# A change to a kernel

A Trainium2 kernel in raw Bass. Each change is traced through the code before it is run; then its result is given, and at the end why.

## The inputs

The reference program's inputs, by name, type and shape:

~~~text
x: float32 [64, 128, 128]
adj: int32 [64, 128, 128]
L0_gnn_a0: float32 [128]
L0_gnn_a1: float32 [128]
L0_gnn_a2: float32 [128]
L0_gnn_a3: float32 [128]
L0_ffn_Wq_pk: float32 [128, 1024]
L0_ffn_pk_keys: float32 [2, 128, 8, 64]
L0_ffn_Wq: float32 [128, 1024]
L0_ffn_keys_table: float32 [131072, 128]
L0_ffn_values_table: float32 [131072, 128]
L0_ffn_Wo: float32 [1024, 128]
L1_gnn_gamma1: float32 [128]
L1_gnn_beta1: float32 [128]
L1_gnn_gamma2: float32 [128]
L1_gnn_beta2: float32 [128]
L1_gnn_W1: float32 [128, 512]
L1_gnn_b1: float32 [512]
L1_gnn_W2: float32 [512, 128]
L1_gnn_b2: float32 [128]
L1_ffn_W_fx: float32 [512, 128]
L1_ffn_b_fx: float32 [512]
L1_ffn_W_x: float32 [512, 128]
L1_ffn_b_x: float32 [512]
L1_ffn_W_slice: float32 [64, 64]
L1_ffn_b_slice: float32 [64]
L1_ffn_temperature: float32 [1, 8, 1, 1]
L1_ffn_hy_in_w: float32 [1168, 512]
L1_ffn_hy_conv_w: float32 [640, 3]
L1_ffn_hy_conv_b: float32 [640]
L1_ffn_hy_dt_bias: float32 [8]
L1_ffn_hy_A_log: float32 [8]
L1_ffn_hy_D: float32 [8]
L1_ffn_hy_fcD_w: float32 [8, 512]
L1_ffn_hy_norm_w: float32 [512]
L1_ffn_hy_out_w: float32 [512, 512]
L1_ffn_out_w: float32 [128, 512]
L1_ffn_out_b: float32 [128]
~~~

## The kernel

This version passes the check below. Parts that the changes do not touch are left out, as marked.

~~~python
from contextlib import ExitStack
import concourse.bass as bass
from concourse import mybir
F32 = mybir.dt.float32
I32 = mybir.dt.int32
U32 = mybir.dt.uint32
ALU = mybir.AluOpType
ACT = mybir.ActivationFunctionType
AX = mybir.AxisListType
B, T, D = 64, 128, 128
HEADS, DK = 8, 64
KEYS, TOPK = 128, 16
ROW = 2 * D
NK_HEAD = KEYS * KEYS
GH, GD = 8, 16
FF = 4 * D // 128
SH, SL, SP_ = 8, 64, 64
DI = SH * SP_
NS = 64
KC = DI // 128
PROJ = 2 * DI + 2 * NS + 2 * SH
XBC, DT = DI, 2 * DI + 2 * NS
EPS = 1e-5
LOWEST = -3.4028235e38
MASKED = -3.0e38
NEG_INF = -9000000000000000.0
SLOPE = 0.2
TEMP_MIN = 1e-6
LOG_MAX = 80.0
EXP_LN = "natural_log_exp_and_others"
RECTS = [(0, 1, 16), (1, 1, 8), (2, 2, 5), (4, 4, 3), (8, 8, 1)]
CAND = sum(r * c for _, r, c in RECTS)
GROUP = 4
GROUPS = TOPK // GROUP
RING = 8
G_LAG = 3
SLOTS = 2 * HEADS * GROUPS + G_LAG + 1
JUNK = 4
FINAL, FINAL_SLOTS = 36, 5
VECTOR_HEADS = (0, 4)
PARAMS = [
    ("a_cols", 4), ("wq", HEADS * D), ("wo", HEADS * D), ("gb_cols", 4), ("b1_cols", FF),
    ("g1_row", D), ("be1_row", D), ("b2_row", D), ("outb_row", D), ("w1", FF * 128), ("w2", FF * D),
    ("wfx", DI), ("bfx_row", DI), ("bslice_row", SL), ("temp_row", SH), ("inw", KC * PROJ),
# ... lines 45 to 47 left out
FACTORS = [("wqpk_t", 16 * D), ("keys_t", 16 * KEYS), ("wx", SH * D), ("bx", SH), ("wslice_t", SL)]
class Tiles:
    pass
def places(table):
    at, found = 0, {}
    for name, width in table:
        found[name] = (at, at + width)
        at += width
    return found, at
TENSOR_HEADS = tuple(h for h in range(HEADS) if h not in VECTOR_HEADS)
def groups_before(h, r):
    heads = VECTOR_HEADS if h in VECTOR_HEADS else TENSOR_HEADS
    return heads.index(h) * GROUPS + r
PARAM_AT, PARAM_COLS = places(PARAMS)
FACTOR_AT, FACTOR_COLS = places(FACTORS)
SIGNALS = """
load_done const_done fold_row fold_mm fold_out
vector_steps scalar_steps
hand_idx hand_w hand_h2T hand_kv hand_x3
a_x_in a_adj_in a_var a_rstd a_h a_hT_ps a_hT a_hTa a_scores a_alpha a_p a_pT_ps a_pT a_o a_h2
a_h2T_ps a_h2T a_sim_ps a_sims a_wdiff a_wexp
g_vec_used g_pe_used g_diag g_head_ps g_head
c_adj_in c_q_ps c_q c_k_ps c_k c_s_ps c_max c_p c_pn c_pT_ps c_pT c_o_ps c_o c_wo c_var c_rstd
c_n c_nT_ps c_nT c_qkv c_qm c_g_ps c_gsc c_gmax c_gp c_gpT_ps c_gpT c_go c_n2 c_n2T_ps c_y2T
c_hid_ps c_gelu c_mlp
d_var d_rstd d_u d_uT_ps d_uT d_l_ps d_z d_e d_fx_ps d_fx d_sw d_st_ps d_stn d_swT_ps d_swT
d_stT_ps d_stT d_z_ps d_x_ps d_dt_ps d_xp d_dta d_silz d_tap d_ln d_dtA d_conv d_dA d_ed
d_xc d_DA_ps d_G_ps d_Gs d_M d_xn_ps d_fd_ps d_xn d_y_ps d_yg d_rr d_ygn d_ygT_ps d_ygT d_ot_ps
d_obd d_R_ps d_R d_f_ps d_out d_stored
""".split()
class Chain:
    def __init__(self, engine, semaphore):
        self.engine, self.semaphore, self.n = engine, semaphore, 0
    def ready(self, behind=0):
        if self.n > behind:
            self.engine.wait_ge(self.semaphore, self.n - behind)
    def did(self, instruction):
        self.n += 1
        instruction.then_inc(self.semaphore, 1)
def over(ap, parts, rows, cols, dim):
    return ap.unsqueeze(dim).broadcast_to([parts, rows, cols])
def lay_out_memory(nc, ctx):
    def sb(name, shape, dtype=F32):
        return ctx.enter_context(nc.sbuf_tensor(name, shape, dtype))
# ... lines 92 to 94 left out
    m.ring = sb("ring", [128, RING, GROUP, ROW])
# ... lines 96 to 102 left out
    m.ident = sb("ident", [128, 128])
    m.causal = sb("causal", [128, 128])
    m.headmask = sb("headmask", [128, GH])
    m.identf = sb("identf", [64, 64])
    m.identb = sb("identb", [64, 64])
    m.identrep = sb("identrep", [64, SH, SL])
    m.ones = sb("ones", [64, 64])
    m.iota = sb("iota", [128, CAND])
    m.hoff = sb("hoff", [128, HEADS, TOPK])
    m.eps = sb("eps", [128, 1])
    m.one = sb("one", [128, 1])
    m.hand_a = sb("hand_a", [128, 2, 128])
    m.hand_g = sb("hand_g", [128, 2, 128])
# ... lines 116 to 119 left out
    m.w_g = sb("w_g", [128, HEADS * TOPK])
    m.kv_g = sb("kv_g", [128, HEADS, ROW])
# ... lines 122 to 130 left out
    m.ahT = sb("ahT", [128, 128])
    m.ahTa = sb("ahTa", [128, 4, 128])
# ... lines 133 to 143 left out
    m.fin = sb("fin", [128, HEADS, TOPK])
    m.pos = sb("pos", [128, 2, TOPK], U32)
    m.posf = sb("posf", [128, 2, TOPK])
    m.junk = sb("junk", [128, JUNK, CAND])
    m.chosen = sb("chosen", [128, HEADS, TOPK])
    m.wsum = sb("wsum", [128, HEADS])
    m.diag = sb("diag", [128, GROUP, 128])
    m.cadj = sb("cadj", [128, 128], I32)
    m.cbias = sb("cbias", [128, 128])
    m.cq = sb("cq", [128, HEADS, 128])
    m.ck = sb("ck", [128, HEADS, 128])
    m.catt = sb("catt", [128, HEADS, 128])
    m.cpT = sb("cpT", [128, HEADS, 128])
    m.coT = m.cq
    m.cnm = sb("cnm", [128, HEADS])
    m.csum = sb("csum", [128, HEADS])
    m.crs = sb("crs", [128, HEADS])
# ... lines 161 to 166 left out
    m.cnT = sb("cnT", [128, 128])
    m.cqkv = sb("cqkv", [128, 128])
    m.cqm = m.ck
# ... lines 170 to 179 left out
    m.dz = sb("dz", [128, SH, SL])
# ... lines 181 to 184 left out
    m.dstn = sb("dstn", [64, SH, SP_])
    m.dswT = sb("dswT", [128, KC, 128])
    m.dstT = sb("dstT", [128, KC, 64])
    m.dxp = sb("dxp", [128, 6, SL + 2])
    m.dxc = sb("dxc", [128, 6, SL])
    m.ddt = sb("ddt", [64, 2 * SH])
    m.ddtm = sb("ddtm", [64, 2 * SH])
    m.ddta = sb("ddta", [64, 2 * SH])
    m.ddA = sb("ddA", [64, 2 * SH])
    m.dsilz = sb("dsilz", [64, DI])
    m.ded = sb("ded", [64, 2, SH, SL])
    m.dL = sb("dL", [64, 2, SH, SL])
    m.dG = sb("dG", [64, SL])
    m.dMf = sb("dMf", [64, SH, SL + 1])
    m.dMb = sb("dMb", [64, SH, SL + 1])
    m.dxn = sb("dxn", [64, SH, SP_])
    m.dfd = sb("dfd", [64, SH])
    m.dyg = sb("dyg", [64, SH, SP_])
    m.dsq = m.ded[:, 0, :, :].rearrange("p h t -> p (h t)")
    m.dss = sb("dss", [64, 2])
    m.dygT = sb("dygT", [128, KC, 64])
    m.dobd = sb("dobd", [128, KC, 128])
    m.dR = sb("dR", [128, KC, 128])
    m.dout = m.dres
    for_name = lambda name: ctx.enter_context(nc.psum_tensor(name, [128, 512], F32))
    m.A0, m.A1, m.G0 = for_name("A0"), for_name("A1"), for_name("G0")
    m.C0, m.C1 = for_name("C0"), for_name("C1")
    m.D0, m.D1, m.D2 = for_name("D0"), for_name("D1"), for_name("D2")
    return m
def heads4(bank, n=128):
    return bank[:, 0:4 * n].rearrange("p (h n) -> p h n", h=4)
def set_up(nc, m, s, params, factors):
    with nc.Block(no_gpsimd_drain=True) as block:
        @block.sync
        def _(sp):
            sp.dma_start(m.factors, factors).then_inc(s["load_done"], 16)
            sp.dma_start(m.params[:, :], params).then_inc(s["load_done"], 16)
        @block.gpsimd
        def _(pool):
            def const(instruction, n=[0]):
                n[0] += 1
                instruction.then_inc(s["const_done"], 1)
                pool.wait_ge(s["const_done"], n[0])
# ... lines 228 to 247 left out
        def _(act):
            act.wait_ge(s["load_done"], 32)
            act.wait_ge(s["fold_mm"], 1)
            for c, bank in enumerate((m.A0, m.A1, m.C0, m.C1)):
                act.activation(m.wsim[:, 512 * c:512 * (c + 1)], bank[:, :], ACT.Copy).then_inc(s["scalar_steps"], 1)
            act.wait_ge(s["fold_row"], 1)
            act.activation(m.ea[:, :], m.ea[:, :], ACT.Exp).then_inc(s["scalar_steps"], 1)
# ... lines 255 to 271 left out
        def _(dve):
            chain = Chain(dve, s["vector_steps"])
            def step(instruction):
                chain.did(instruction)
                chain.ready()
            dve.wait_ge(s["load_done"], 32)
            dve.tensor_scalar(m.ea[:, :], m.p["alog_row"][0:64], LOG_MAX, None, ALU.min).then_inc(s["fold_row"], 1)
            dve.tensor_copy(m.sims[0:64, 0:SH, :], over(m.f["bx"], 64, SH, 128, 2)).then_inc(s["fold_out"], 1)
            step(dve.memset(m.eps[:, :], EPS))
            step(dve.memset(m.one[:, :], 1.0))
            step(dve.memset(m.ones[:, :], 1.0))
            step(dve.tensor_scalar(m.invt[:, :], m.p["temp_row"], TEMP_MIN, None, ALU.max))
            step(dve.reciprocal(m.invt[:, :], m.invt[:, :]))
            for k in range(KC):
                cols = m.p["hyout"][:, DI * k:DI * (k + 1)]
                step(dve.tensor_scalar(cols, cols, m.p["normw"][:, k:k + 1], None, ALU.mult))
            dve.wait_ge(s["const_done"], 2)
# ... lines 289 to 301 left out
def turn(nc, m, s, dram, a=None, g=None, c=None, d=None):
    do_a, do_g, do_c, do_d = a is not None, g is not None, c is not None, d is not None
    p = m.p
    def gathered_by(n):
        per_turn = HEADS * GROUPS // RING
        return (g * per_turn + n // RING + 1) * (16 * GROUP)
    c_at = {(9 * k) // 4: k for k in range(26)}
    d_at = {3 * k + 1: k for k in range(18)}
    with nc.Block(no_gpsimd_drain=True) as block:
        @block.sync
        def _(sp):
            if do_a:
                sp.dma_start(m.ax[:, :], dram["x"][a]).then_inc(s["a_x_in"], 16)
                sp.dma_start(m.aadj[:, :], dram["adj"][a]).then_inc(s["a_adj_in"], 16)
            if do_c:
                sp.dma_start(m.cadj[:, :], dram["adj"][c]).then_inc(s["c_adj_in"], 16)
            if do_d:
                sp.wait_ge(s["d_out"], 1)
                sp.dma_start(dram["out"][d], m.dout[:, :]).then_inc(s["d_stored"], 16)
                sp.wait_ge(s["d_stored"], 16)
# ... lines 322 to 339 left out
        def _(pe):
            def transpose(out, in_, n):
                return pe.transpose(out, in_, m.ident[0:n, 0:n])
            def stage_a(slot):
                if slot == 2:
                    pe.wait_ge(s["a_h"], 1)
                    transpose(m.A0[:, 0:128], m.ah[:, :], 128).then_inc(s["a_hT_ps"], 1)
                if slot == 3:
                    pe.wait_ge(s["a_hTa"], 1)
                    pe.matmul(m.A1[:, :], m.ahT[:, :], m.ahTa[:, :, :], start=True, stop=True).then_inc(s["a_scores"], 1)
                if slot == 5:
                    pe.wait_ge(s["a_p"], 1)
                    transpose(m.A0[:, 0:128], m.ap[:, :], 128).then_inc(s["a_pT_ps"], 1)
                if slot == 6:
                    pe.wait_ge(s["a_pT"], 1)
                    pe.matmul(m.A1[:, 0:128], m.apT[:, :], m.ah[:, :], start=True, stop=True).then_inc(s["a_o"], 1)
                if slot == 8:
                    pe.wait_ge(s["a_h2"], 1)
                    transpose(m.A0[:, 0:128], m.ah[:, :], 128).then_inc(s["a_h2T_ps"], 1)
                if 9 <= slot < 13:
                    k = slot - 9
                    pe.wait_ge(s["a_h2T"], 1)
                    if k >= 2:
                        pe.wait_ge(s["a_sims"], k - 1)
                    pe.matmul((m.A1, m.A0)[k % 2][:, :], m.hand_a[:, 1, :], m.wsim[:, 512 * k:512 * (k + 1)],
                              start=True, stop=True).then_inc(s["a_sim_ps"], 1)
            def stage_g(slot):
                n, second = divmod(slot - G_LAG, 2)
                if second or not 0 <= n < HEADS * GROUPS or n // GROUPS in VECTOR_HEADS:
                    return
                h, r = divmod(n, GROUPS)
                i = TENSOR_HEADS.index(h)
                pe.wait_ge(s["gathered"][n % RING], gathered_by(n))
                pe.wait_ge(s["g_diag"], groups_before(h, r) + 1)
                if r == 0 and i >= 2:
                    pe.wait_ge(s["g_head"], i - 1)
                for k in range(GROUP):
                    last = pe.matmul(m.G0[:, ROW * (i % 2):ROW * (i % 2 + 1)], m.diag[:, k, :], m.ring[:, n % RING, k, :],
                                     start=(r == 0 and k == 0), stop=(r == GROUPS - 1 and k == GROUP - 1))
                last.then_inc(s["g_pe_used"], 1)
            def stage_c(k):
                if k in (1, 2):
                    half = k - 1
                    pe.wait_ge(s["hand_h2T"], 1)
                    bank = heads4((m.C0, m.C1)[half])
                    for j in range(4):
                        h = 4 * half + j
                        last = pe.matmul(bank[:, j, :], p["wq"][:, D * h:D * (h + 1)], m.hand_c[:, 1, :],
                                         start=True, stop=True)
                    last.then_inc(s["c_q_ps"], 1)
                if k in (3, 4):
                    half = k - 3
                    pe.wait_ge(s["hand_kv"], 1)
                    pe.wait_ge(s["c_q"], half + 1)
                    bank = heads4((m.C0, m.C1)[half])
                    for j in range(4):
# ... lines 396 to 463 left out
            def stage_d(k):
# ... lines 465 to 490 left out
                if k == 7:
                    pe.wait_ge(s["d_stT"], 1)
                    pe.wait_ge(s["d_swT"], 1)
                    for j in range(KC):
                        last = pe.matmul(m.D2[0:64, :], m.dstT[:, j, :], inw[:, j, 0:DI],
                                         start=(j == 0), stop=(j == KC - 1))
                    last.then_inc(s["d_z_ps"], 1)
                    for j in range(KC):
                        last = pe.matmul(m.D0[0:64, 0:2 * SH], m.dstT[:, j, :], inw[:, j, DT:PROJ],
                                         start=(j == 0), stop=(j == KC - 1))
                    last.then_inc(s["d_dt_ps"], 1)
                    for q in range(6):
                        first = XBC + 128 * min(q, 4) + 64 * (q == 5)
                        rows = 128 if q < 4 else 64
                        for j in range(KC):
                            last = pe.matmul(m.D1[0:rows, 64 * q:64 * (q + 1)], inw[:, j, first:first + rows],
                                             m.dstT[:, j, :], start=(j == 0), stop=(j == KC - 1))
                    last.then_inc(s["d_x_ps"], 1)
                if k == 10:
                    pe.wait_ge(s["d_silz"], 1)
                    pe.wait_ge(s["d_ed"], 1)
                    pe.matmul(m.D1[0:64, :], m.ones[:, :], m.ded[:, 0, :, :], start=True, stop=True)
                    pe.matmul(m.D2[0:64, :], m.ones[:, :], m.ded[:, 1, :, :], start=True, stop=True)\
                        .then_inc(s["d_DA_ps"], 1)
                    pe.wait_ge(s["d_xc"], 1)
                    pe.matmul(m.D0[0:64, 0:SL], m.dxc[0:64, 4, :], m.dxc[0:64, 5, :], start=True, stop=True)\
                        .then_inc(s["d_G_ps"], 1)
                if k == 11:
                    pe.wait_ge(s["d_Gs"], 1)
                    fcd = p["fcd"].rearrange("p (k n) -> p k n", k=KC)
# ... lines 521 to 572 left out
        def _(act):
            steps = Chain(act, s["scalar_steps"])
            def copy(out, in_):
                return act.activation(out, in_, ACT.Copy)
            def rstd(out, mv, ready):
                steps.did(act.activation(out[:, 0:1], mv[:, 1:2], ACT.Ln, bias=m.eps[:, :]))
                steps.ready()
                act.activation(out[:, 1:2], out[:, 0:1], ACT.Exp, scale=-0.5).then_inc(ready, 1)
            def stage_a(slot):
                if slot == 1:
                    act.wait_ge(s["a_var"], 1)
                    rstd(m.arstd, m.amv, s["a_rstd"])
                if slot == 2:
                    act.wait_ge(s["a_hT_ps"], 1)
                    copy(m.ahT[:, :], m.A0[:, 0:128]).then_inc(s["a_hT"], 1)
                if slot == 4:
                    act.wait_ge(s["a_alpha"], 1)
                    act.activation(m.ap[:, :], m.alpha[:, :], ACT.Exp, bias=m.anm[:, 0:1],
                                   accum_out=m.anm[:, 1:2]).then_inc(s["a_p"], 1)
                if slot == 5:
                    act.wait_ge(s["a_pT_ps"], 1)
                    copy(m.apT[:, :], m.A0[:, 0:128]).then_inc(s["a_pT"], 1)
                if slot == 7:
                    act.wait_ge(s["a_var"], 2)
                    rstd(m.arstd, m.amv, s["a_rstd"])
                if slot == 8:
                    act.wait_ge(s["a_h2T_ps"], 1)
                    copy(m.hand_a[:, 1, :], m.A0[:, 0:128]).then_inc(s["a_h2T"], 1)
                if 9 <= slot < 13:
                    k = slot - 9
                    act.wait_ge(s["a_sim_ps"], k + 1)
                    copy(m.sims[:, 4 * k:4 * k + 4, :], heads4((m.A1, m.A0)[k % 2])).then_inc(s["a_sims"], 1)
                if slot == FINAL + HEADS // 2 * FINAL_SLOTS + 1:
                    act.wait_ge(s["a_wdiff"], 1)
                    act.activation(m.fin[:, :, :], m.fin[:, :, :], ACT.Exp).then_inc(s["a_wexp"], 1)
            def stage_g(slot):
                n, second = divmod(slot - G_LAG, 2)
                if not 0 <= n < HEADS * GROUPS or n // GROUPS in VECTOR_HEADS:
                    return
                h, r = divmod(n, GROUPS)
                before = groups_before(h, r)
                if not second:
                    if before == 0:
                        act.wait_ge(s["hand_w"], 1)
                    else:
                        act.wait_ge(s["g_pe_used"], before)
                    for k in range(GROUP):
                        at = h * TOPK + r * GROUP + k
                        last = act.activation(m.diag[:, k, :], m.ident[:, :], ACT.Copy, scale=m.w_g[:, at:at + 1])
                    last.then_inc(s["g_diag"], 1)
                elif r == GROUPS - 1:
                    act.wait_ge(s["g_pe_used"], before + 1)
                    if before < GROUPS and do_c:
                        act.wait_ge(s["hand_kv"], 1)
                    half = ROW * (TENSOR_HEADS.index(h) % 2)
                    copy(m.kv_g[:, h, :], m.G0[:, half:half + ROW]).then_inc(s["g_head"], 1)
            def exps(ready):
                for h in range(HEADS):
                    last = act.activation(m.catt[:, h, :], m.catt[:, h, :], ACT.Exp, bias=m.cnm[:, h:h + 1],
                                          accum_out=m.csum[:, h:h + 1])
                last.then_inc(ready, 1)
            def stage_c(k):
                for first, at, ready, out in ((1, s["c_q_ps"], s["c_q"], m.cq), (3, s["c_k_ps"], s["c_k"], m.ck),
                                              (8, s["c_pT_ps"], s["c_pT"], m.cpT), (10, s["c_o_ps"], s["c_o"], m.coT),
                                              (19, s["c_gpT_ps"], s["c_gpT"], m.cpT)):
                    if k in (first, first + 1):
                        half = k - first
                        act.wait_ge(at, half + 1)
                        copy(out[:, 4 * half:4 * half + 4, :], heads4((m.C0, m.C1)[half])).then_inc(ready, 1)
                if k == 7:
                    act.wait_ge(s["c_max"], 1)
                    exps(s["c_p"])
                if k in (13, 14):
                    act.wait_ge(s["c_var"], k - 12)
                    rstd(m.crstd, m.cmv, s["c_rstd"])
                if k == 15:
                    act.wait_ge(s["c_nT_ps"], 1)
                    act.activation(m.cnT[:, :], m.C1[:, 0:128], ACT.Identity, bias=p["gb_cols"][:, 1:2],
                                   scale=p["gb_cols"][:, 0:1]).then_inc(s["c_nT"], 1)
                if k == 18:
                    act.wait_ge(s["c_gmax"], 1)
                    exps(s["c_gp"])
                if k == 22:
                    act.wait_ge(s["c_var"], 3)
                    rstd(m.crstd, m.cmv, s["c_rstd"])
                if k == 23:
                    act.wait_ge(s["c_n2T_ps"], 1)
                    act.activation(m.cy2T[:, :], m.C1[:, 0:128], ACT.Identity, bias=p["gb_cols"][:, 3:4],
                                   scale=p["gb_cols"][:, 2:3]).then_inc(s["c_y2T"], 1)
                if k == 24:
                    act.wait_ge(s["c_hid_ps"], 1)
                    for f in range(FF):
                        last = act.activation(m.cgT[:, f, :], m.C0[:, 128 * f:128 * (f + 1)], ACT.Gelu,
                                              bias=p["b1_cols"][:, f:f + 1])
                    last.then_inc(s["c_gelu"], 1)
                    act.preload_act_table_set(EXP_LN)
            def stage_d(k):
# ... lines 670 to 683 left out
                if k == 7:
                    act.wait_ge(s["d_x_ps"], 1)
                    copy(m.dxp[:, 0:4, 2:SL + 2], heads4(m.D1, 64))
                    copy(m.dxp[0:64, 4:6, 2:SL + 2], m.D1[0:64, 256:384].rearrange("p (a b) -> p a b", a=2))\
                        .then_inc(s["d_xp"], 1)
                if k == 8:
                    act.wait_ge(s["d_dta"], 1)
                    steps.did(act.activation(m.ddta[:, :], m.ddta[:, :], ACT.Exp))
                    steps.ready()
                    act.activation(m.ddta[:, :], m.ddta[:, :], ACT.Ln, bias=m.one[0:64, :]).then_inc(s["d_ln"], 1)
                    act.wait_ge(s["d_xp"], 1)
                    for q in range(6):
                        rows = 128 if q < 4 else 64
                        last = act.activation(m.dxc[0:rows, q, :], m.dxp[0:rows, q, 2:SL + 2], ACT.Identity,
                                              bias=p["convb"][0:rows, q:q + 1],
                                              scale=p["convw"][0:rows, 3 * q + 2:3 * q + 3])
                    last.then_inc(s["d_tap"], 1)
                if k == 9:
                    act.wait_ge(s["d_dtA"], 1)
                    act.activation(m.ddA[:, :], m.ddA[:, :], ACT.Exp, scale=-1.0).then_inc(s["d_dA"], 1)
                    act.activation(m.dsilz[:, :], m.D2[0:64, :], ACT.Silu).then_inc(s["d_silz"], 1)
                    act.wait_ge(s["d_conv"], 1)
                    act.activation(m.dxc[:, :, :], m.dxc[:, :, :], ACT.Silu).then_inc(s["d_xc"], 1)
                    act.preload_act_table_set(EXP_LN)
                if k == 10:
                    act.wait_ge(s["d_G_ps"], 1)
                    copy(m.dG[:, :], m.D0[0:64, 0:SL]).then_inc(s["d_Gs"], 1)
                if k == 11:
                    act.wait_ge(s["d_xn_ps"], 1)
                    copy(m.dxn[:, :, :], m.D1[0:64, :].rearrange("p (h c) -> p h c", h=SH)).then_inc(s["d_xn"], 1)
                if k == 13:
                    act.wait_ge(s["d_yg"], 1)
                    steps.did(act.activation(m.dsq, m.dyg[:, :, :].rearrange("p h c -> p (h c)"), ACT.Square,
                                             accum_out=m.dss[:, 0:1]))
# ... lines 718 to 720 left out
                    steps.ready()
                    act.activation(m.dss[:, 0:1], m.dss[:, 1:2], ACT.Exp, scale=-0.5).then_inc(s["d_rr"], 1)
                if k == 14:
                    act.wait_ge(s["d_ygT_ps"], 1)
                    copy(m.dygT[:, :, :], heads4(m.D0, 64)).then_inc(s["d_ygT"], 1)
                if k == 15:
                    act.wait_ge(s["d_ot_ps"], 1)
# ... lines 728 to 730 left out
                if k == 16:
                    act.wait_ge(s["d_R_ps"], 1)
                    copy(m.dR[:, :, :], heads4(m.D2)).then_inc(s["d_R"], 1)
            act.preload_act_table_set(EXP_LN)
            if do_c:
                copy(m.kv_c[:, :, :], m.kv_g[:, :, :]).then_inc(s["hand_kv"], 1)
            for slot in range(SLOTS):
                if do_a:
                    stage_a(slot)
                if do_c and slot in c_at:
                    stage_c(c_at[slot])
                if do_d and slot in d_at:
                    stage_d(d_at[slot])
                if do_g:
                    stage_g(slot)
        @block.vector
        def _(dve):
            chain = Chain(dve, s["vector_steps"])
            def step(instruction):
                chain.did(instruction)
                chain.ready()
            def moments(x, stats, mv, ready):
                step(dve.bn_stats(stats, x))
                dve.bn_aggr(mv, stats).then_inc(ready, 1)
            def normalize(out, x, mv, rstd):
                return dve.tensor_scalar(out, x, mv[:, 0:1], rstd[:, 1:2], ALU.subtract, ALU.mult)
# ... lines 757 to 769 left out
            def pairs(out, first, second):
                at = 0
                for i0, rows, cols in RECTS:
                    o = out[:, :, at:at + rows * cols].rearrange("p h (i j) -> p h i j", i=rows)
                    x = first[:, :, i0:i0 + rows].unsqueeze(3).broadcast_to([128, HEADS, rows, cols])
                    y = second[:, :, 0:cols].unsqueeze(2).broadcast_to([128, HEADS, rows, cols])
                    if rows == 1:
                        o, x, y = o[:, :, 0, :], x[:, :, 0, :], y[:, :, 0, :]
                    if cols == 1:
                        o, x, y = o[:, :, :, 0], x[:, :, :, 0], y[:, :, :, 0]
                    chain.did(dve.tensor_tensor(o, x, y, ALU.add))
                    at += rows * cols
            def stage_a(slot):
                if slot == 0:
                    dve.wait_ge(s["a_x_in"], 16)
                    moments(m.ax[:, :], m.ast[:, :], m.amv[:, :], s["a_var"])
                if slot == 1:
                    dve.wait_ge(s["a_rstd"], 1)
                    normalize(m.ah[:, :], m.ax[:, :], m.amv, m.arstd).then_inc(s["a_h"], 1)
                    dve.wait_ge(s["a_adj_in"], 16)
                    for k in range(4):
                        dve.tensor_scalar(m.amask[:, k, :], m.aadj[:, :], float(k + 1), None, ALU.is_equal)
                    step(dve.memset(m.alpha[:, :], NEG_INF / SLOPE))
                if slot == 2:
                    dve.wait_ge(s["a_hT"], 1)
                    for k in range(4):
                        last = dve.tensor_scalar(m.ahTa[:, k, :], m.ahT[:, :], p["a_cols"][:, k:k + 1], None, ALU.mult)
                    last.then_inc(s["a_hTa"], 1)
                if slot == 3:
                    dve.wait_ge(s["a_scores"], 1)
                    for k in range(4):
                        step(dve.copy_predicated(m.alpha[:, :], m.amask[:, k, :], m.A1[:, 128 * k:128 * (k + 1)]))
                    step(dve.scalar_tensor_tensor(out=m.alpha[:, :], in0=m.alpha[:, :], scalar=SLOPE,
                                                  in1=m.alpha[:, :], op0=ALU.mult, op1=ALU.max))
                    dve.tensor_reduce(m.anm[:, 0:1], m.alpha[:, :], AX.X, ALU.max, negate=True).then_inc(s["a_alpha"], 1)
                if slot == 4:
                    dve.wait_ge(s["a_p"], 1)
                    step(dve.reciprocal(m.anm[:, 2:3], m.anm[:, 1:2]))
                if slot == 6:
                    dve.wait_ge(s["a_o"], 1)
                    step(dve.scalar_tensor_tensor(out=m.hand_a[:, 0, :], in0=m.A1[:, 0:128], scalar=m.anm[:, 2:3],
                                                  in1=m.ax[:, :], op0=ALU.mult, op1=ALU.add))
                    moments(m.hand_a[:, 0, :], m.ast[:, :], m.amv[:, :], s["a_var"])
                if slot == 7:
                    dve.wait_ge(s["a_rstd"], 2)
                    normalize(m.ah[:, :], m.hand_a[:, 0, :], m.amv, m.arstd).then_inc(s["a_h2"], 1)
                for i in range(0, 16, 2):
                    if slot == 13 + (4 * i) // 3:
# ... lines 818 to 857 left out
            def stage_g(slot):
                n, second = divmod(slot - G_LAG, 2)
                if not 0 <= n < HEADS * GROUPS or n // GROUPS not in VECTOR_HEADS:
                    return
                h, r = divmod(n, GROUPS)
                if not second:
                    dve.wait_ge(s["gathered"][n % RING], gathered_by(n))
                for k in (2 * second, 2 * second + 1):
                    i = h * TOPK + r * GROUP + k
                    row, weight, acc = m.ring[:, n % RING, k, :], m.w_g[:, i:i + 1], m.kv_g[:, h, :]
                    if r == 0 and k == 0:
                        if h == 0 and do_c:
                            dve.wait_ge(s["hand_kv"], 1)
                        step(dve.tensor_scalar(acc, row, weight, None, ALU.mult))
                    else:
                        step(dve.scalar_tensor_tensor(out=acc, in0=row, scalar=weight, in1=acc,
                                                      op0=ALU.mult, op1=ALU.add))
                if second:
                    dve.sem_inc(s["g_vec_used"], 1)
            def stage_c(k):
                if k == 0:
                    dve.wait_ge(s["c_adj_in"], 16)
                    step(dve.tensor_scalar(m.cbias[:, :], m.cadj[:, :], 0.0, 1.0, ALU.is_gt, ALU.subtract))
                    step(dve.tensor_scalar(m.cbias[:, :], m.cbias[:, :], -MASKED, None, ALU.mult))
                if k in (5, 6):
                    half = k - 5
                    dve.wait_ge(s["c_s_ps"], half + 1)
                    step(dve.scalar_tensor_tensor(out=m.catt[:, 4 * half:4 * half + 4, :],
                                                  in0=heads4((m.C0, m.C1)[half]), scalar=float(D) ** -0.5,
                                                  in1=over(m.causal[:, :], 128, 4, 128, 1),
                                                  op0=ALU.mult, op1=ALU.add))
                if k == 6:
                    dve.tensor_reduce(m.cnm[:, :], m.catt[:, :, :], AX.X, ALU.max, negate=True).then_inc(s["c_max"], 1)
                if k == 7:
                    dve.wait_ge(s["c_p"], 1)
                    step(dve.reciprocal(m.crs[:, :], m.csum[:, :]))
                    dve.tensor_tensor(m.catt[:, :, :], m.catt[:, :, :], over(m.crs[:, :], 128, HEADS, 128, 2),
                                      ALU.mult).then_inc(s["c_pn"], 1)
                if k == 12:
                    dve.wait_ge(s["c_wo"], 1)
                    step(dve.tensor_tensor(m.cx2[:, :], m.C0[:, 0:D], m.hand_c[:, 0, :], ALU.add))
                    moments(m.cx2[:, :], m.cst[:, :], m.cmv[:, :], s["c_var"])
                if k == 13:
                    dve.wait_ge(s["c_rstd"], 1)
                    step(normalize(m.cy[:, :], m.cx2[:, :], m.cmv, m.crstd))
                    moments(m.cy[:, :], m.cst[:, :], m.cmv[:, :], s["c_var"])
                if k == 14:
                    dve.wait_ge(s["c_rstd"], 2)
                    normalize(m.cn[:, :], m.cy[:, :], m.cmv, m.crstd).then_inc(s["c_n"], 1)
                    dve.wait_ge(s["c_n"], 1)
                    step(dve.tensor_tensor(m.cqkv[:, :], m.cn[:, :], p["g1_row"], ALU.mult))
                    dve.tensor_tensor(m.cqkv[:, :], m.cqkv[:, :], p["be1_row"], ALU.add).then_inc(s["c_qkv"], 1)
                if k == 15:
                    dve.wait_ge(s["c_nT"], 1)
                    dve.tensor_tensor(m.cqm[:, :, :], over(m.cnT[:, :], 128, GH, 128, 1),
                                      over(m.headmask[:, :], 128, GH, 128, 2), ALU.mult).then_inc(s["c_qm"], 1)
                if k in (16, 17):
                    half = k - 16
                    dve.wait_ge(s["c_g_ps"], half + 1)
                    step(dve.scalar_tensor_tensor(out=m.catt[:, 4 * half:4 * half + 4, :],
                                                  in0=heads4((m.C0, m.C1)[half]), scalar=float(GD) ** -0.5,
                                                  in1=over(m.cbias[:, :], 128, 4, 128, 1),
                                                  op0=ALU.mult, op1=ALU.add))
                if k == 17:
                    dve.tensor_reduce(m.cnm[:, :], m.catt[:, :, :], AX.X, ALU.max, negate=True).then_inc(s["c_gmax"], 1)
                if k == 18:
                    dve.wait_ge(s["c_gp"], 1)
# ... lines 925 to 940 left out
            def stage_d(k):
# ... lines 942 to 974 left out
                if k == 7:
# ... lines 976 to 978 left out
                    dve.scalar_tensor_tensor(out=m.ddta[:, :], in0=m.ddt[:, :], scalar=-1.0, in1=m.ddt[:, :],
                                             op0=ALU.mult, op1=ALU.min).then_inc(s["d_dta"], 1)
                if k == 8:
                    dve.wait_ge(s["d_ln"], 1)
                    step(dve.tensor_tensor(m.ddt[:, :], m.ddta[:, :], m.ddtm[:, :], ALU.add))
                    dve.tensor_tensor(m.ddA[:, :], m.ddt[:, :], m.ea[:, :], ALU.mult).then_inc(s["d_dtA"], 1)
                    dve.wait_ge(s["d_tap"], 1)
                    for tap in (1, 0):
                        for q in range(6):
                            rows = 128 if q < 4 else 64
                            last = dve.scalar_tensor_tensor(
                                out=m.dxc[0:rows, q, :], in0=m.dxp[0:rows, q, tap:tap + SL],
                                scalar=p["convw"][0:rows, 3 * q + tap:3 * q + tap + 1],
                                in1=m.dxc[0:rows, q, :], op0=ALU.mult, op1=ALU.add)
                        if tap:
                            step(last)
                    last.then_inc(s["d_conv"], 1)
                if k == 9:
                    dve.wait_ge(s["d_dA"], 1)
                    for way, ident in enumerate((m.identf, m.identb)):
                        last = dve.tensor_tensor(m.ded[:, way, :, :], over(ident[:, :], 64, SH, SL, 1),
                                                 over(m.ddA[:, SH * way:SH * (way + 1)], 64, SH, SL, 2), ALU.mult)
                    last.then_inc(s["d_ed"], 1)
                if k == 10:
                    dve.wait_ge(s["d_DA_ps"], 1)
                    flat = m.dL[:, :, :, :].rearrange("p w h t -> p w (h t)")
                    starts = m.identrep[:, :, :].rearrange("p h t -> p (h t)")
                    dve.tensor_tensor_scan(flat[:, 0, :], m.D1[0:64, :], starts, 0.0, ALU.mult, ALU.add)
                    step(dve.tensor_tensor_scan(flat[:, 1, ::-1], m.D2[0:64, ::-1], starts[:, ::-1], 0.0,
# ... lines 1008 to 1020 left out
                if k == 12:
                    dve.wait_ge(s["d_xn"], 1)
                    step(dve.tensor_tensor(m.dyg[:, :, :], m.dxn[:, :, :], over(m.dfd[:, :], 64, SH, SP_, 2), ALU.mult))
                    dve.wait_ge(s["d_y_ps"], 1)
                    step(dve.tensor_tensor(m.dyg[:, :, :], m.D2[0:64, :].rearrange("p (h c) -> p h c", h=SH),
                                           m.dyg[:, :, :], ALU.add))
                    dve.wait_ge(s["d_silz"], 1)
                    dve.tensor_tensor(m.dyg[:, :, :], m.dyg[:, :, :],
                                      m.dsilz[:, :].rearrange("p (h c) -> p h c", h=SH), ALU.mult).then_inc(s["d_yg"], 1)
                if k == 13:
                    dve.wait_ge(s["d_rr"], 1)
                    dve.tensor_scalar(m.dyg[:, :, :], m.dyg[:, :, :], m.dss[:, 0:1], None, ALU.mult)\
                        .then_inc(s["d_ygn"], 1)
                if k == 17:
                    dve.wait_ge(s["d_f_ps"], 1)
                    dve.tensor_tensor(m.dout[:, :], m.D0[:, 0:D], m.dres[:, :], ALU.add).then_inc(s["d_out"], 1)
            if do_g:
                dve.tensor_copy(m.idx_g[:, :], m.idx_a[:, :]).then_inc(s["hand_idx"], 1)
                dve.tensor_copy(m.w_g[:, :], m.w_a[:, :]).then_inc(s["hand_w"], 1)
            if do_d:
                step(dve.tensor_copy(m.x3_d[:, :], m.x3_c[:, :]))
# ... lines 1042 to 1055 left out
def two_layers(nc, x, adj, table, params, factors, out, graphs=B):
    dram = {"x": x, "adj": adj, "table": table, "out": out}
    with ExitStack() as ctx:
        m = lay_out_memory(nc, ctx)
        s = {name: ctx.enter_context(nc.semaphore(name)) for name in SIGNALS}
        s["gathered"] = [ctx.enter_context(nc.semaphore(f"gathered{i}")) for i in range(RING)]
        first, last = s["load_done"].num, s["d_stored"].num
        assert last - first + 1 == len(SIGNALS)
        def again():
            nc.vector.sem_clear(range(first, last + 1))
            nc.all_engine_barrier(sem_only=True)
# ... lines 1067 to 1086 left out
    def chunks(w, n):
        return w.reshape(n, -1, w.shape[-1]).transpose(1, 0, 2).reshape(w.shape[0] // n, -1)
    def rows(v, n=128):
        return np.broadcast_to(v.reshape(1, -1), (n, v.size))
    def fill(table, parts, made):
        cols = []
        for name, width in table:
            v = made[name]
            assert v.shape[1] == width, (name, v.shape, width)
            if v.shape[0] < parts:
                v = np.concatenate([v, np.zeros((parts - v.shape[0], width), v.dtype)])
            cols.append(v)
        return np.ascontiguousarray(np.concatenate(cols, 1))
    def conv(w):
        zero = np.zeros((64, w.shape[1]), w.dtype)
        w = np.concatenate([w[:DI + NS], zero, w[DI + NS:], zero])
        return chunks(w, 6)
# ... lines 1104 to 1130 left out
def kernel(**inputs):
    import concourse.bacc as _bacc
    from concourse.bass_utils import run_bass_kernel_spmd as _run
    nc = _bacc.Bacc("TRN2", target_bir_lowering=False, num_devices=1)
    arrays = lay_out_inputs(inputs)
    args = {n: nc.dram_tensor(n, a.shape, mybir.dt.from_np(a.dtype), kind="ExternalInput").ap()
            for n, a in arrays.items()}
    out = nc.dram_tensor("out", (B, T, D), F32, kind="ExternalOutput").ap()
    two_layers(nc, out=out, **args)
    return _run(nc, [arrays], core_ids=[0]).results[0]["out"]
~~~

## The check

Each version is built for the chip and then run in the instruction-level simulator with its race detector on. The run must end, and the outputs must be finite and agree with the reference within bounds. A version can fail by a data race, a semaphore race, a deadlock, NaN or inf, wrong values, a read of memory that it has not written, or a refusal by the build. The simulator fills memory that was never written with NaN and refuses most reads of bytes that still belong to an earlier tile.

## Change 1, to the kernel above

~~~diff
--- before.py
+++ after.py
@@ -35,6 +35,7 @@
 RING = 8
 G_LAG = 3
 SLOTS = 2 * HEADS * GROUPS + G_LAG + 1
+DIAGS, DIAG_AHEAD = 2, 2
 JUNK = 4
 FINAL, FINAL_SLOTS = 36, 5
 VECTOR_HEADS = (0, 4)
@@ -64,14 +65,14 @@
 load_done const_done fold_row fold_mm fold_out
 vector_steps scalar_steps
 hand_idx hand_w hand_h2T hand_kv hand_x3
-a_x_in a_adj_in a_var a_rstd a_h a_hT_ps a_hT a_hTa a_scores a_alpha a_p a_pT_ps a_pT a_o a_h2
+a_x_in a_adj_in a_var a_rstd a_h a_hT_ps a_hTa a_scores a_alpha a_p a_pT_ps a_pT a_o a_h2
 a_h2T_ps a_h2T a_sim_ps a_sims a_wdiff a_wexp
 g_vec_used g_pe_used g_diag g_head_ps g_head
-c_adj_in c_q_ps c_q c_k_ps c_k c_s_ps c_max c_p c_pn c_pT_ps c_pT c_o_ps c_o c_wo c_var c_rstd
+c_adj_in c_q_ps c_q c_k_ps c_k c_s_ps c_max c_p c_rs c_pn c_pT_ps c_pT c_o_ps c_o c_wo c_var c_rstd
 c_n c_nT_ps c_nT c_qkv c_qm c_g_ps c_gsc c_gmax c_gp c_gpT_ps c_gpT c_go c_n2 c_n2T_ps c_y2T
 c_hid_ps c_gelu c_mlp
 d_var d_rstd d_u d_uT_ps d_uT d_l_ps d_z d_e d_fx_ps d_fx d_sw d_st_ps d_stn d_swT_ps d_swT
-d_stT_ps d_stT d_z_ps d_x_ps d_dt_ps d_xp d_dta d_silz d_tap d_ln d_dtA d_conv d_dA d_ed
+d_stT_ps d_stT d_z_ps d_x_ps d_dt_ps d_xp d_dta d_silz d_tap d_ln d_dtA d_conv d_dA
 d_xc d_DA_ps d_G_ps d_Gs d_M d_xn_ps d_fd_ps d_xn d_y_ps d_yg d_rr d_ygn d_ygT_ps d_ygT d_ot_ps
 d_obd d_R_ps d_R d_f_ps d_out d_stored
 """.split()
@@ -106,7 +107,6 @@
     m.identf = sb("identf", [64, 64])
     m.identb = sb("identb", [64, 64])
     m.identrep = sb("identrep", [64, SH, SL])
-    m.ones = sb("ones", [64, 64])
     m.iota = sb("iota", [128, CAND])
     m.hoff = sb("hoff", [128, HEADS, TOPK])
     m.eps = sb("eps", [128, 1])
@@ -147,7 +147,7 @@
     m.junk = sb("junk", [128, JUNK, CAND])
     m.chosen = sb("chosen", [128, HEADS, TOPK])
     m.wsum = sb("wsum", [128, HEADS])
-    m.diag = sb("diag", [128, GROUP, 128])
+    m.diag = sb("diag", [128, DIAGS, GROUP, 128])
     m.cadj = sb("cadj", [128, 128], I32)
     m.cbias = sb("cbias", [128, 128])
     m.cq = sb("cq", [128, HEADS, 128])
@@ -191,16 +191,15 @@
     m.ddtm = sb("ddtm", [64, 2 * SH])
     m.ddta = sb("ddta", [64, 2 * SH])
     m.ddA = sb("ddA", [64, 2 * SH])
-    m.dsilz = sb("dsilz", [64, DI])
-    m.ded = sb("ded", [64, 2, SH, SL])
+    m.dsilz = m.dstn[:, :, :].rearrange("p h c -> p (h c)")
     m.dL = sb("dL", [64, 2, SH, SL])
     m.dG = sb("dG", [64, SL])
     m.dMf = sb("dMf", [64, SH, SL + 1])
     m.dMb = sb("dMb", [64, SH, SL + 1])
-    m.dxn = sb("dxn", [64, SH, SP_])
+    m.dxn = m.dz[0:64]
     m.dfd = sb("dfd", [64, SH])
     m.dyg = sb("dyg", [64, SH, SP_])
-    m.dsq = m.ded[:, 0, :, :].rearrange("p h t -> p (h t)")
+    m.dsq = m.dL[:, 0, :, :].rearrange("p h t -> p (h t)")
     m.dss = sb("dss", [64, 2])
     m.dygT = sb("dygT", [128, KC, 64])
     m.dobd = sb("dobd", [128, KC, 128])
@@ -279,7 +278,6 @@
             dve.tensor_copy(m.sims[0:64, 0:SH, :], over(m.f["bx"], 64, SH, 128, 2)).then_inc(s["fold_out"], 1)
             step(dve.memset(m.eps[:, :], EPS))
             step(dve.memset(m.one[:, :], 1.0))
-            step(dve.memset(m.ones[:, :], 1.0))
             step(dve.tensor_scalar(m.invt[:, :], m.p["temp_row"], TEMP_MIN, None, ALU.max))
             step(dve.reciprocal(m.invt[:, :], m.invt[:, :]))
             for k in range(KC):
@@ -371,10 +369,11 @@
                 i = TENSOR_HEADS.index(h)
                 pe.wait_ge(s["gathered"][n % RING], gathered_by(n))
                 pe.wait_ge(s["g_diag"], groups_before(h, r) + 1)
-                if r == 0 and i >= 2:
-                    pe.wait_ge(s["g_head"], i - 1)
+                if r == 0 and i > 0:
+                    pe.wait_ge(s["g_head"], i)
                 for k in range(GROUP):
-                    last = pe.matmul(m.G0[:, ROW * (i % 2):ROW * (i % 2 + 1)], m.diag[:, k, :], m.ring[:, n % RING, k, :],
+                    last = pe.matmul(m.G0[:, 0:ROW], m.diag[:, groups_before(h, r) % DIAGS, k, :],
+                                     m.ring[:, n % RING, k, :],
                                      start=(r == 0 and k == 0), stop=(r == GROUPS - 1 and k == GROUP - 1))
                 last.then_inc(s["g_pe_used"], 1)
             def stage_c(k):
@@ -508,10 +507,12 @@
                     last.then_inc(s["d_x_ps"], 1)
                 if k == 10:
                     pe.wait_ge(s["d_silz"], 1)
-                    pe.wait_ge(s["d_ed"], 1)
-                    pe.matmul(m.D1[0:64, :], m.ones[:, :], m.ded[:, 0, :, :], start=True, stop=True)
-                    pe.matmul(m.D2[0:64, :], m.ones[:, :], m.ded[:, 1, :, :], start=True, stop=True)\
-                        .then_inc(s["d_DA_ps"], 1)
+                    pe.wait_ge(s["d_dA"], 1)
+                    for bank, way, ident in ((m.D1, 0, m.identf), (m.D2, 1, m.identb)):
+                        for h in range(SH):
+                            dA = m.ddA[:, SH * way + h:SH * way + h + 1].broadcast_to([64, SL])
+                            last = pe.matmul(bank[0:64, SL * h:SL * (h + 1)], dA, ident[:, :], start=True, stop=True)
+                    last.then_inc(s["d_DA_ps"], 1)
                     pe.wait_ge(s["d_xc"], 1)
                     pe.matmul(m.D0[0:64, 0:SL], m.dxc[0:64, 4, :], m.dxc[0:64, 5, :], start=True, stop=True)\
                         .then_inc(s["d_G_ps"], 1)
@@ -584,7 +585,10 @@
                     rstd(m.arstd, m.amv, s["a_rstd"])
                 if slot == 2:
                     act.wait_ge(s["a_hT_ps"], 1)
-                    copy(m.ahT[:, :], m.A0[:, 0:128]).then_inc(s["a_hT"], 1)
+                    copy(m.ahT[:, :], m.A0[:, 0:128])
+                    for k in range(4):
+                        last = act.activation(m.ahTa[:, k, :], m.A0[:, 0:128], ACT.Copy, scale=p["a_cols"][:, k:k + 1])
+                    last.then_inc(s["a_hTa"], 1)
                 if slot == 4:
                     act.wait_ge(s["a_alpha"], 1)
                     act.activation(m.ap[:, :], m.alpha[:, :], ACT.Exp, bias=m.anm[:, 0:1],
@@ -605,32 +609,40 @@
                 if slot == FINAL + HEADS // 2 * FINAL_SLOTS + 1:
                     act.wait_ge(s["a_wdiff"], 1)
                     act.activation(m.fin[:, :, :], m.fin[:, :, :], ACT.Exp).then_inc(s["a_wexp"], 1)
-            def stage_g(slot):
-                n, second = divmod(slot - G_LAG, 2)
-                if not 0 <= n < HEADS * GROUPS or n // GROUPS in VECTOR_HEADS:
+            def diagonals(slot):
+                n, second = divmod(slot - G_LAG + DIAG_AHEAD, 2)
+                if second or not 0 <= n < HEADS * GROUPS or n // GROUPS in VECTOR_HEADS:
                     return
                 h, r = divmod(n, GROUPS)
                 before = groups_before(h, r)
-                if not second:
-                    if before == 0:
-                        act.wait_ge(s["hand_w"], 1)
-                    else:
-                        act.wait_ge(s["g_pe_used"], before)
-                    for k in range(GROUP):
-                        at = h * TOPK + r * GROUP + k
-                        last = act.activation(m.diag[:, k, :], m.ident[:, :], ACT.Copy, scale=m.w_g[:, at:at + 1])
-                    last.then_inc(s["g_diag"], 1)
-                elif r == GROUPS - 1:
-                    act.wait_ge(s["g_pe_used"], before + 1)
-                    if before < GROUPS and do_c:
-                        act.wait_ge(s["hand_kv"], 1)
-                    half = ROW * (TENSOR_HEADS.index(h) % 2)
-                    copy(m.kv_g[:, h, :], m.G0[:, half:half + ROW]).then_inc(s["g_head"], 1)
+                if before == 0:
+                    act.wait_ge(s["hand_w"], 1)
+                if before >= DIAGS:
+                    act.wait_ge(s["g_pe_used"], before - DIAGS + 1)
+                for k in range(GROUP):
+                    at = h * TOPK + r * GROUP + k
+                    last = act.activation(m.diag[:, before % DIAGS, k, :], m.ident[:, :], ACT.Copy,
+                                          scale=m.w_g[:, at:at + 1])
+                last.then_inc(s["g_diag"], 1)
+            def stage_g(slot):
+                n, second = divmod(slot - G_LAG, 2)
+                h, r = divmod(n, GROUPS)
+                if not second or r != GROUPS - 1 or h not in TENSOR_HEADS:
+                    return
+                act.wait_ge(s["g_pe_used"], groups_before(h, r) + 1)
+                if h == TENSOR_HEADS[0] and do_c:
+                    act.wait_ge(s["hand_kv"], 1)
+                copy(m.kv_g[:, h, :], m.G0[:, 0:ROW]).then_inc(s["g_head"], 1)
             def exps(ready):
                 for h in range(HEADS):
                     last = act.activation(m.catt[:, h, :], m.catt[:, h, :], ACT.Exp, bias=m.cnm[:, h:h + 1],
                                           accum_out=m.csum[:, h:h + 1])
                 last.then_inc(ready, 1)
+            def normalize_rows():
+                act.wait_ge(s["c_rs"], 1)
+                for h in range(HEADS):
+                    last = act.activation(m.catt[:, h, :], m.catt[:, h, :], ACT.Copy, scale=m.crs[:, h:h + 1])
+                last.then_inc(s["c_pn"], 1)
             def stage_c(k):
                 for first, at, ready, out in ((1, s["c_q_ps"], s["c_q"], m.cq), (3, s["c_k_ps"], s["c_k"], m.ck),
                                               (8, s["c_pT_ps"], s["c_pT"], m.cpT), (10, s["c_o_ps"], s["c_o"], m.coT),
@@ -649,6 +661,10 @@
                     act.wait_ge(s["c_nT_ps"], 1)
                     act.activation(m.cnT[:, :], m.C1[:, 0:128], ACT.Identity, bias=p["gb_cols"][:, 1:2],
                                    scale=p["gb_cols"][:, 0:1]).then_inc(s["c_nT"], 1)
+                    act.wait_ge(s["c_nT"], 1)
+                    for h in range(GH):
+                        last = act.activation(m.cqm[:, h, :], m.cnT[:, :], ACT.Copy, scale=m.headmask[:, h:h + 1])
+                    last.then_inc(s["c_qm"], 1)
                 if k == 18:
                     act.wait_ge(s["c_gmax"], 1)
                     exps(s["c_gp"])
@@ -701,7 +717,7 @@
                 if k == 9:
                     act.wait_ge(s["d_dtA"], 1)
                     act.activation(m.ddA[:, :], m.ddA[:, :], ACT.Exp, scale=-1.0).then_inc(s["d_dA"], 1)
-                    act.activation(m.dsilz[:, :], m.D2[0:64, :], ACT.Silu).then_inc(s["d_silz"], 1)
+                    act.activation(m.dsilz, m.D2[0:64, :], ACT.Silu).then_inc(s["d_silz"], 1)
                     act.wait_ge(s["d_conv"], 1)
                     act.activation(m.dxc[:, :, :], m.dxc[:, :, :], ACT.Silu).then_inc(s["d_xc"], 1)
                     act.preload_act_table_set(EXP_LN)
@@ -735,8 +751,12 @@
             if do_c:
                 copy(m.kv_c[:, :, :], m.kv_g[:, :, :]).then_inc(s["hand_kv"], 1)
             for slot in range(SLOTS):
+                if do_g:
+                    diagonals(slot)
                 if do_a:
                     stage_a(slot)
+                if do_c and slot - 1 in c_at and c_at[slot - 1] == 7:
+                    normalize_rows()
                 if do_c and slot in c_at:
                     stage_c(c_at[slot])
                 if do_d and slot in d_at:
@@ -790,11 +810,6 @@
                     for k in range(4):
                         dve.tensor_scalar(m.amask[:, k, :], m.aadj[:, :], float(k + 1), None, ALU.is_equal)
                     step(dve.memset(m.alpha[:, :], NEG_INF / SLOPE))
-                if slot == 2:
-                    dve.wait_ge(s["a_hT"], 1)
-                    for k in range(4):
-                        last = dve.tensor_scalar(m.ahTa[:, k, :], m.ahT[:, :], p["a_cols"][:, k:k + 1], None, ALU.mult)
-                    last.then_inc(s["a_hTa"], 1)
                 if slot == 3:
                     dve.wait_ge(s["a_scores"], 1)
                     for k in range(4):
@@ -890,9 +905,7 @@
                     dve.tensor_reduce(m.cnm[:, :], m.catt[:, :, :], AX.X, ALU.max, negate=True).then_inc(s["c_max"], 1)
                 if k == 7:
                     dve.wait_ge(s["c_p"], 1)
-                    step(dve.reciprocal(m.crs[:, :], m.csum[:, :]))
-                    dve.tensor_tensor(m.catt[:, :, :], m.catt[:, :, :], over(m.crs[:, :], 128, HEADS, 128, 2),
-                                      ALU.mult).then_inc(s["c_pn"], 1)
+                    dve.reciprocal(m.crs[:, :], m.csum[:, :]).then_inc(s["c_rs"], 1)
                 if k == 12:
                     dve.wait_ge(s["c_wo"], 1)
                     step(dve.tensor_tensor(m.cx2[:, :], m.C0[:, 0:D], m.hand_c[:, 0, :], ALU.add))
@@ -907,10 +920,6 @@
                     dve.wait_ge(s["c_n"], 1)
                     step(dve.tensor_tensor(m.cqkv[:, :], m.cn[:, :], p["g1_row"], ALU.mult))
                     dve.tensor_tensor(m.cqkv[:, :], m.cqkv[:, :], p["be1_row"], ALU.add).then_inc(s["c_qkv"], 1)
-                if k == 15:
-                    dve.wait_ge(s["c_nT"], 1)
-                    dve.tensor_tensor(m.cqm[:, :, :], over(m.cnT[:, :], 128, GH, 128, 1),
-                                      over(m.headmask[:, :], 128, GH, 128, 2), ALU.mult).then_inc(s["c_qm"], 1)
                 if k in (16, 17):
                     half = k - 16
                     dve.wait_ge(s["c_g_ps"], half + 1)
@@ -993,12 +1002,6 @@
                         if tap:
                             step(last)
                     last.then_inc(s["d_conv"], 1)
-                if k == 9:
-                    dve.wait_ge(s["d_dA"], 1)
-                    for way, ident in enumerate((m.identf, m.identb)):
-                        last = dve.tensor_tensor(m.ded[:, way, :, :], over(ident[:, :], 64, SH, SL, 1),
-                                                 over(m.ddA[:, SH * way:SH * (way + 1)], 64, SH, SL, 2), ALU.mult)
-                    last.then_inc(s["d_ed"], 1)
                 if k == 10:
                     dve.wait_ge(s["d_DA_ps"], 1)
                     flat = m.dL[:, :, :, :].rearrange("p w h t -> p w (h t)")
@@ -1026,7 +1029,7 @@
                                            m.dyg[:, :, :], ALU.add))
                     dve.wait_ge(s["d_silz"], 1)
                     dve.tensor_tensor(m.dyg[:, :, :], m.dyg[:, :, :],
-                                      m.dsilz[:, :].rearrange("p (h c) -> p h c", h=SH), ALU.mult).then_inc(s["d_yg"], 1)
+                                      m.dstn[:, :, :], ALU.mult).then_inc(s["d_yg"], 1)
                 if k == 13:
                     dve.wait_ge(s["d_rr"], 1)
                     dve.tensor_scalar(m.dyg[:, :, :], m.dyg[:, :, :], m.dss[:, 0:1], None, ALU.mult)\
~~~

### Trace

1. Hunks in order.
 - New constants `DIAGS, DIAG_AHEAD = 2, 2`.
 - Signals: `a_hT` and `d_ed` go, `c_rs` comes.
 - Memory: `m.ones` and `m.ded` go. `m.diag` becomes `[128, 2, 4, 128]`. `dsilz` is a view of `dstn`, `dxn` a view of `dz[0:64]`, and `dsq` a view of `dL[:, 0]`.
 - Set-up: the memset of `ones` goes.
 - Tensor engine `stage_g`: only `G0[:, 0:256]` is used, diag is indexed by parity, and the wait is `g_head >= i`.
 - Tensor engine `stage_d` k=10: 16 matmuls with a broadcast `ddA` column.
 - Scalar engine: it makes `ahTa`, runs `diagonals` ahead, has a new `stage_g`, `normalize_rows` and `cqm`, and writes `dsilz` through the view.
 - Vector engine: the `ahTa`, catt scaling, `cqm` and `ded` work goes. The final gate multiply reads `dstn`.

2. Signals and layout. `first` is still `load_done` and `last` is still `d_stored`, so the length assertion counts the same list. Is each view made after its base? `dz` and `dstn` precede `dsilz` and `dxn`, and `dL` is allocated above `dsq`. `m.dz[0:64]` leaves two dimensions implicit, and its users slice it as `m.dxn[:, :, :]`, which has shape [64, 8, 64]. Space per partition: diag grows by 2 KiB, while `ones`, `dsilz`, `ded` and `dxn` free more than 8 KiB. No printed line still names `ones`, `ded`, `a_hT` or `d_ed`.

3. Diagonal slots. The tensor heads are 1, 2, 3, 5, 6, 7. For n=4, `before`=0, the diagonals run at slot 2·4+3−2 = 9 after `hand_w`, and the matmuls run at slot 11. For n=5, `before`=1, slot 11 writes buffer 1 with no wait on the tensor engine. The last turn's readers ended at the block boundary, so this buffer is free. For n=6, `before`=2, slot 13 writes buffer 0 after `g_pe_used >= 1`, which is the end of group 0, its last reader. For n=8, `before`=4, slot 17 waits for 3, which is n=6 at slot 15. For n=20, the first group after head 4, `before`=12 and slot 41 waits for 11, long since issued. For n=31, `before`=23 and slot 63 waits for 22, which is n=29 at slot 61. `SLOTS` is 68, so all run. The reuse is ordered.

4. Could the earlier diagonals deadlock? Scalar slot 2n+1 waits for tensor slot 2n−1 at the latest, and tensor slot 2n+3 waits for scalar slot 2n+1. Each wait points to an earlier slot, so this adds no cycle. `g_diag` still counts once per group, and the tensor engine waits for `groups_before + 1`.

5. `G0` with one half. Head 1 (i=0) ends at n=7, tensor slot 17. The scalar engine copies it at slot 18 after `g_pe_used >= 4`. Head 2 (i=1) starts at n=8, slot 19, and waits for `g_head >= 1`. Head 7 (i=5) waits for 5, which is met by head 6's copy. Tensor writes no longer overlap the scalar read of the same bank, which the Trainium skill's PSUM page makes a collision whenever bank and quadrant match. The first matmul of each head has `start`, which clears the whole bank's written bits, and the remaining 15 accumulate over the same 256 columns. No second group is open there.

6. New scalar `stage_g` edges. Slot 0 gives n=−2 and second=1, hence h=−1, which is not in `TENSOR_HEADS`, so it returns. Slot 67 gives n=32 and h=8, so it returns as well. The `hand_kv` wait now sits on head 1's copy, the first scalar write to `kv_g`. The vector engine keeps its own wait at head 0.

7. `ahTa` on the scalar engine. It reads `A0[:, 0:128]` after `a_hT_ps`, writes `ahT`, then four scaled copies from PSUM rather than from `ahT`, so there is no same-engine read after write. The shape of `p["a_cols"][:, k:k + 1]` is [128, 1], a legal per-partition scale. The tensor engine waits for `a_hTa`, on the last of five in-order scalar instructions; the skill's PSUM page calls that queue strict FIFO. `A0` is next written at slot 5, after `a_p`, which follows on the same scalar queue. The removed vector wait on `a_hT` guarded only the removed reads.

8. Row normalization. k=7 is at slot 63//4 = 15, so `normalize_rows` runs at slot 16; k=8 is at slot 18. The chain is `exps` → `c_p` → reciprocal → `c_rs` → eight in-place copies → `c_pn`. Could the in-place copy read stale exponentials? No: `c_rs` depends on `c_p`, which the last exponential raises. `c_pn` gets one increment as before from this softmax. Could the tensor engine already sit on `c_pn` at slot 15 and block the scalar engine? Scalar `stage_g` at slot 15 has second=0 and returns, `d_at` has no slot 15, `diagonals(16)` has second=1, and scalar `stage_a` has nothing at slot 16. The scalar engine reaches the copies with no tensor wait between. The later reciprocal at k=18 is partly left out; its printed `c_gp` wait comes after these scalar reads.

9. `cqm`. The scalar engine writes `cnT`, waits for its own `c_nT >= 1`, then writes eight copies scaled by `headmask` columns and raises `c_qm` on the last. The shape matches [128, 8, 128]. `cqm` aliases `ck`, whose tensor reads for scores precede `c_max`, and the scalar engine waited for that at k=7. The wait on itself closes the read after write.

10. The decay matmuls. Formerly `ones.T @ ded` gave, for every row, the sum over p of ident[p, t]·ddA[p, h]. Now lhsT[p, m] = ddA[p, 8·way+h] for all m, and rhs is `ident`, so out[m, t] = Σ ddA[p, h]·ident[p, t]. This is the same value with the same way-to-ident pairing. Columns 64h to 64h+64 over 8 heads fill 512, one bank. Each matmul is a whole group, so clearing bits between neighbours loses no data. Is a zero-step stationary operand legal? Partitions come from dim 0 and the free step 0 is an ordinary element step, with K=64 and M=64. The skill states a column-step range only for fast weight load, and 0 lies in it.

11. Order around those matmuls. `ddA` is read after `d_dA`, raised by the scalar exponential. `D2` was read by the Silu, covered by `d_silz`. `D1` was read by the `dxp` copies, issued earlier on the scalar queue than `d_silz`. The vector engine reaches the scans by `d_DA_ps`, on the last matmul of the second bank, which covers both banks.

12. `dsilz` over `dstn`. The write is at k=9. Tensor projections at k=7 waited for `d_stT`, so the transposes of `dstn` are over, and the scalar engine waited for `d_x_ps` after them. The vector read at k=12 waits for `d_silz`, and reads 8×64 in the same order as the flattened write. Any other reader of `dstn` lies in the left-out part of `stage_d`.

13. `dxn` over `dz`, and `dsq` over `dL`. `dxn` is written at k=11 after `d_xn_ps`. The printed tensor work by then uses `dswT`, made before k=7. Uses of `dz` itself are left out, so nothing printed shows a later one. `dsq` is written after `d_yg`, which follows the vector engine's scans and its wait for `d_y_ps`. The left-out lines 1008 to 1020 hold the `dL` readers ahead of that multiply on the vector queue.

14. Weighing. The diag parity, the `G0` handover and the moved producers each have a completing wait. The riskiest new access is the overlay of `dxn` on `dz`, whose earlier uses are not printed; the printed closure is `d_xn_ps` after the `d_swT` wait at k=7. Next is the broadcast stationary operand, whose arithmetic and geometry agree. No fault was met in the printed lines, so the forecast is a pass.

Verdict before the run: it passes the check (chance of passing: 85 in 100).

### Result

The version passed the check.

## Why change 1 passed

A near version failed with a data race:

~~~text
PsumBankConflict: PSUM bank conflict (core 0): PE WRITE(G0) and the earlier Activation READ(G0) both use PSUM bank 2, partitions 0-31, and nothing orders them: the earlier instruction is Activation instruction #59 and engine PE is only synchronized with Activation instructions through #58.
Prior Instruction I-1511 : ACT Activation wait:S[g_pe_used]>=4 out=[dt.float32@kv_g_set+256:[[2048, 128], [1, 256]]] in=[dt.float32@G0_set:[[512, 128], [1, 256]], 0, 1, 0] func=ActivationFunctionType.Copy  update:S[g_head]++1
[cut]
~~~

From that version to this one:

~~~diff
--- before.py
+++ after.py
@@ -370,9 +370,9 @@
                 pe.wait_ge(s["gathered"][n % RING], gathered_by(n))
                 pe.wait_ge(s["g_diag"], groups_before(h, r) + 1)
-                if r == 0 and i >= 2:
-                    pe.wait_ge(s["g_head"], i - 1)
+                if r == 0 and i > 0:
+                    pe.wait_ge(s["g_head"], i)
                 for k in range(GROUP):
-                    last = pe.matmul(m.G0[:, ROW * (i % 2):ROW * (i % 2 + 1)],
-                                     m.diag[:, groups_before(h, r) % DIAGS, k, :], m.ring[:, n % RING, k, :],
+                    last = pe.matmul(m.G0[:, 0:ROW], m.diag[:, groups_before(h, r) % DIAGS, k, :],
+                                     m.ring[:, n % RING, k, :],
                                      start=(r == 0 and k == 0), stop=(r == GROUPS - 1 and k == GROUP - 1))
                 last.then_inc(s["g_pe_used"], 1)
@@ -633,6 +633,5 @@
                 if h == TENSOR_HEADS[0] and do_c:
                     act.wait_ge(s["hand_kv"], 1)
-                half = ROW * (TENSOR_HEADS.index(h) % 2)
-                copy(m.kv_g[:, h, :], m.G0[:, half:half + ROW]).then_inc(s["g_head"], 1)
+                copy(m.kv_g[:, h, :], m.G0[:, 0:ROW]).then_inc(s["g_head"], 1)
             def exps(ready):
                 for h in range(HEADS):
~~~

The weakest place is bank `G0`, which the tensor engine may fill for one head only after the scalar engine has copied the previous head out.

In the kernel before the change, the next head's diagonals were issued on the scalar queue after that copy. The tensor engine's `g_diag` wait therefore also covered it. With `DIAG_AHEAD`, head 2's first diagonals (n=8) are issued at slot 17 and head 1's copy at slot 18, so `g_diag >= 5` no longer implies the copy. The passing version states the order itself: `if r == 0 and i > 0:` with `pe.wait_ge(s["g_head"], i)`. With that wait, one half of the bank suffices.

The near version kept alternating halves and `if r == 0 and i >= 2:`, so head 2 (i=1) did not wait for `g_head`. Its message shows this. The earlier read is the copy to `kv_g_set+256`, head 1, which waits for `g_pe_used>=4`. PE is synchronized only through Activation #58, and the copy is #59. The PE write is likely head 2's first matmul.

The rule comes from the message, and the PSUM page agrees: two engines in one bank and quadrant collide even at disjoint columns, so separate halves do not help.

The trace in hindsight. The forecast was right. Step 5 decided it: it traced head 1's copy at slot 18, head 2's start at slot 19 and `g_head >= 1`, and cited the collision rule per bank and quadrant. It did not say that running diagonals ahead removes the cover that `g_diag` gave. Its "Tensor writes no longer overlap the scalar read" is wrong about the kernel before the change, where `g_diag` already ordered that read before the next head's writes.

Step 13 is false in "The printed tensor work by then uses `dswT`": the printed k=7 matmuls read `m.dstT` and `inw`, and only a wait names `d_swT`.

Steps 12, 13 and part of 8 rested on left-out lines. Step 14 ranked `dxn` over `dz` as riskiest on that basis. The pass settles those overlays and the zero-step stationary operand for this check only; the chip was not run.

To carry over. When a producer is moved ahead on its queue, check which other instruction its semaphore used to cover, here a copy out of a PSUM bank, and whether a direct wait now orders the next write to that bank, even at other columns.
